# A change to a kernel

A Trainium2 kernel in raw Bass. Each change is traced through the code before it is run; then its result is given, and at the end why.

## The inputs

From the reference program:

~~~python
kernel_name = 'mk_adaln_d2_jaxref_r8_f45a03'
~~~

The reference program's inputs, by name, type and shape:

~~~text
L0_attn_data: float32 [1, 2048, 512]
L0_attn_mask: int32 [512, 512]
L0_attn_weight: float32 [512, 512]
L0_attn_bias: float32 [512]
L0_ffn_gate_w: float32 [1376, 512]
L0_ffn_up_w: float32 [1376, 512]
L0_ffn_down_w: float32 [512, 1376]
L0_ffn_gate_a: float32 [16, 512]
L0_ffn_gate_b: float32 [1376, 16]
L0_ffn_up_a: float32 [16, 512]
L0_ffn_up_b: float32 [1376, 16]
L0_ffn_down_a: float32 [16, 1376]
L0_ffn_down_b: float32 [512, 16]
L0_c: float32 [1, 512]
L0_wmod: float32 [512, 3072]
L1_attn_W_in: float32 [2048, 512]
L1_attn_conv_w: float32 [1024, 4]
L1_attn_conv_b: float32 [1024]
L1_attn_W_x: float32 [64, 1024]
L1_attn_W_dt: float32 [1024, 32]
L1_attn_b_dt: float32 [1024]
L1_attn_A_log: float32 [1024, 16]
L1_attn_D: float32 [1024]
L1_attn_W_out: float32 [512, 1024]
L1_ffn_base_W: float32 [512, 512]
L1_ffn_router_W: float32 [8, 512]
L1_ffn_lora_A: float32 [8, 512, 16]
L1_ffn_lora_B: float32 [8, 16, 512]
L1_c: float32 [1, 512]
L1_wmod: float32 [512, 3072]
~~~

## The kernel

This version passes the check below. Parts that the changes do not touch are left out, as marked.

~~~python
from contextlib import ExitStack
from concourse import mybir
F32 = mybir.dt.float32
F16 = mybir.dt.float16
I32 = mybir.dt.int32
U32 = mybir.dt.uint32
ALU = mybir.AluOpType
ACT = mybir.ActivationFunctionType
X = mybir.AxisListType.X
P = 128
T = 2048
D = 512
KD = D // P
HID = 1376
KH = -(-HID // P)
# ... lines 16 to 18 left out
CH = 256
# ... lines 20 to 25 left out
TAPS = 4
NE = 8
ER = NE * LORA
RA = NE + ER
# ... lines 30 to 67 left out
def build(nc, A, out):
    with ExitStack() as ctx:
        def sb(name, shape, dt=F32, c=ctx):
            return c.enter_context(nc.sbuf_tensor(name, shape, dt))
        def ps(name, shape, c):
            return c.enter_context(nc.psum_tensor(name, shape, F32))
        def sems(names, c=ctx):
            return {n: c.enter_context(nc.semaphore(n)) for n in names.split()}
        x2_dram = nc.dram_tensor("x2_scratch", (T, D), F32, kind="Internal").ap()
        bt_dram = nc.dram_tensor("bt_scratch", (NCH, 1, (NS + KC) * CH), F32, kind="Internal").ap()
        wi_h = sb("wi_h", [P, KD, 2 * DI], F16)
        wi_l = sb("wi_l", [P, KD, 2 * DI], F16)
        wo = sb("wo", [P, KI, D])
        ba_h = sb("ba_h", [P, KD, D], F16)
        ba_l = sb("ba_l", [P, KD, D], F16)
        lb = sb("lb", [P, D])
        wx = sb("wx", [P, KI, RDT + 2 * NS])
        ra_h = sb("ra_h", [P, KD, RA], F16)
        ra_l = sb("ra_l", [P, KD, RA], F16)
# ... lines 87 to 93 stand in the diff
        h_l = sb("h_l", [P, KD, CH], F16)
        x2 = sb("x2", [P, TT, D])
        taps = sb("taps", [P, KI, TAPS + 1])
# ... lines 97 to 109 stand in the diff
            g_h = sb("g_h", [P, KD, HID], F16, layer0)
            g_l = sb("g_l", [P, KD, HID], F16, layer0)
            u_h = sb("u_h", [P, KD, HID], F16, layer0)
            u_l = sb("u_l", [P, KD, HID], F16, layer0)
            d_h = sb("d_h", [P, KH, D], F16, layer0)
            d_l = sb("d_l", [P, KH, D], F16, layer0)
            mod0 = sb("mod0", [P, 2, D], F32, layer0)
            scale0 = sb("scale0", [P, 2, KD], F32, layer0)
            shift0 = sb("shift0", [P, 2, KD], F32, layer0)
            ga_bias = sb("ga_bias", [P, D], F32, layer0)
            W0 = {"w0_h": w0_h, "w0_l": w0_l, "g_h": g_h, "g_l": g_l, "u_h": u_h, "u_l": u_l, "d_h": d_h, "d_l": d_l,
                  "mod0": mod0, "scale0": scale0, "shift0": shift0, "ga_bias": ga_bias}
            W0.update(W)
            with ExitStack() as c:
                layer_0(nc, A, x2_dram, W0, c, sb, ps, sems)
        with ExitStack() as c:
            layer_1(nc, A, x2_dram, bt_dram, out, W, c, sb, ps, sems)
def products(pe, out, left, right, first=True, last=True):
    n = len(left)
    for k, ((lh, ll), (rh, rl)) in enumerate(zip(left, right)):
        pe.matmul(out, lh, rh, start=(first and k == 0), stop=False)
        pe.matmul(out, lh, rl, start=False, stop=False)
        mm = pe.matmul(out, ll, rh, start=False, stop=(last and k == n - 1))
    return mm
def layer_0(nc, A, x2_dram, W, c, sb, ps, sems):
# ... lines 135 to 137 left out
    x1r = W["x2"]
    scaled = sb("scaled", [P, D], F32, c)
    h1_h, h1_l = W["h_h"], W["h_l"]
    h2_h = sb("h2_h", [P, KD, CH], F16, c)
    h2_l = sb("h2_l", [P, KD, CH], F16, c)
    hid_h = sb("hid_h", [P, KH, CH], F16, c)
    hid_l = sb("hid_l", [P, KH, CH], F16, c)
    RING = 3
    sil = sb("sil", [P, RING, CH], F32, c)
    hT = sb("hT", [P, TT, KD, P], F32, c)
    hid = sb("hid", [P, RING, CH], F32, c)
    stats = sb("stats", [P, TT, 6], F32, c)
    mv = sb("mv", [P, TT, 2], F32, c)
    veps = sb("veps", [P, TT], F32, c)
    rstd = sb("rstd", [P, TT], F32, c)
    wm = sb("wm", [P, KD, D], F32, c)
    stage = sb("stage1", [P, 2048], F32, c)
    bsum = sb("bsum", [P, 2 * DI], F32, c)
    msum = sb("msum1", [P, 2, D], F32, c)
# ... lines 157 to 163 stand in the diff
    early = [flat(W[n]).bitcast(F32)[:, j * 2048:(j + 1) * 2048] for n in ("wi_h", "wi_l") for j in range(2)]
    early += [flat(hid_h).bitcast(F32), flat(hid_l).bitcast(F32)]
    wmod = [W["wo"][:, j * KD:(j + 1) * KD] for j in range(2)] + [wm[:]]
    b_f, b_s = bsum[0:6 * LORA, 0:HID], flat(W["ba_h"])[0:6 * LORA, 0:HID]
    a_f, a_s = stage[0:6 * LORA, 0:2 * D], W["lb"][0:6 * LORA, :].bitcast(F16)
    d_f = flat(wm)[0:LK, 0:HID + D]
    da_s, db_s = flat(W["ba_l"])[0:LK, 0:HID], flat(W["ba_h"])[0:LK, HID:HID + D]
    silu_cb = stage[:, 2 * D:3 * D].rearrange("p (k q) -> p k q", k=KD)
    mask_sum, mask_on, blk32 = gate1[:, 0:KD * NB], gate1[:, KD * NB:2 * KD * NB], gate1[:, P:2 * P]
    picked = scaled[:].rearrange("p (m q) -> p m q", q=P)
    ps_t = ps("ps_t", [P, TT, KD, P], c)
    ps_gu = ps("ps_gu", [P, 4, 2, CH], c)
    ps_o = ps("ps_o", [P, TT, D], c)
    S = sems("x_loaded xb_done stats_done aggr_done veps_done rstd_done norm_done hT_done t_mm t_hi t_lo "
             "lin_mm o_used x1_done x1r_done gu_mm sil_done hid_done hid_hi hid_lo down_mm x2_done "
             "wm_loaded wm_used st_loaded st_pre st_hi st_used prep_step prep_sum prep_mm prep_read "
# ... lines 180 to 189 left out
    mod_at = (mod_bank, ps_o[:, 1], turn_bank[1], mod_bank, mod_bank, turn_bank[0])
# ... lines 191 to 203 left out
    def pair(q):
        tiles = (2 * q, 2 * q + 1) if q < DPAIRS - 1 else (2 * q,)
        piece = (0, 0, 1, 1, 2, 3)[q]
        rows = hid_rows(tiles[0])
        at = (tiles[0] - down_tiles[piece][0]) * D
        slot = SLOT[NP + piece]
        return tiles, piece, rows, slice(at, at + len(tiles) * D), early[slot][0:rows, at:at + len(tiles) * D]
    def pair_part(t, q):
        tiles, _, rows, _, _ = pair(q)
        return t[0:rows, tiles[0]:tiles[-1] + 1].rearrange("p k n -> p (k n)")
# ... lines 214 to 218 left out
    ga, gb = W["mod0"][:, 0, :], W["mod0"][:, 1, :]
# ... lines 220 to 226 left out
    def _(sp):
# ... lines 228 to 244 left out
        def down_piece(j):
# ... lines 246 to 248 left out
            rows = hid_rows(a)
            src = A["down_w"][a * P:a * P + (b - a - 1) * P + rows, :]
# ... lines 251 to 253 left out
            else:
                sp.dma_start(early[SLOT[n]][0:rows, 0:D], src).then_inc(stage_in[SLOT[n]], 16)
        sp.dma_start(cvec[:], A["c"]).then_inc(S["cvec_loaded"], 16)
        sp.dma_start(xa[:], x_v[0]).then_inc(S["x_loaded"], 16)
        sp.dma_start(W["ident"][:], A["ident"]).then_inc(W["const_loaded"], 16)
        sp.dma_start(blk32, A["blk32"]).then_inc(W["const_loaded"], 16)
# ... lines 260 to 268 left out
        sp.dma_start(W["ga_bias"][:], A["bias"].to_broadcast([P, D])).then_inc(S["bias_loaded"], 16)
# ... lines 270 to 293 left out
        def prep(k):
# ... lines 295 to 310 left out
            if k == 5:
                staged(7, A["router_A"], KD * RA)
                staged(8, A["lora_B"], D)
            if k == 6:
                sp.wait_ge(S["st_used"], 9)
                sp.dma_start(stage[32:34, 0:DI], A["conv_row"].to_broadcast([2, DI])).then_inc(S["st_loaded"], 16)
        def chunk(k):
            sp.wait_ge(S["t_mm"], value(k, 4, 3))
            if k == LASTK:
                sp.wait_ge(W["x2_stored"], 16)
# ... lines 321 to 323 left out
        def store(k):
            sp.wait_ge(S["x2_done"], value(k, TT, 1))
            sp.dma_start(x2_v[k], x1r[:]).then_inc(W["x2_stored"], 16)
# ... lines 327 to 336 left out
        sp.dma_start(W["wx"][:], A["W_x"]).then_inc(W["wx_loaded"], 16)
        sp.dma_start(W["taps"][:], A["conv"]).then_inc(W["wx_loaded"], 16)
        sp.dma_start(W["d_vec"][:], A["D"]).then_inc(W["wx_loaded"], 16)
        sp.dma_start(W["expert"][:], A["expert"]).then_inc(W["wx_loaded"], 16)
# ... lines 341 to 346 left out
        sp.wait_ge(W["wx_loaded"], 16 * 4)
    @block.tensor
    def _(pe):
        pe.wait_ge(W["const_loaded"], 32)
# ... lines 351 to 361 left out
        def modulation(i):
# ... lines 363 to 370 left out
            if MODS[i] in (2, 5):
                for k in range(KD):
                    mm = pe.matmul(mod_at[i], silu_cb[:, k, :], w[:, k], start=(k == 0), stop=(k == KD - 1))
            else:
                for q in range(KD):
                    for k in range(KD):
                        mm = pe.matmul(mod_at[i][:, q:q + 1], w[:, k, q * P:(q + 1) * P], W["silu_c"][:, 0, k:k + 1],
                                       start=(k == 0), stop=(k == KD - 1))
            mm.then_inc(S["wmod_used"], 1)
        def lora(n):
# ... lines 381 to 389 left out
            for a in range(0, HID, D):
                b = min(HID, a + D)
                mm = pe.matmul(ps_lora[:, a:b], a_s[:, at:at + P], b_s[:, a:b], start=True, stop=True)
            mm.then_inc(S["lora_mm"], 1)
        def down_lora(q):
            tiles, _, rows, _, _ = pair(q)
# ... lines 396 to 401 left out
            for j, k in enumerate(tiles):
                mm = pe.matmul(ps_o[0:rows, j], da_s[:, k * P:k * P + rows], db_s, start=True, stop=True)
            mm.then_inc(S["lora_mm"], 1)
        def linear(n, first):
            for t in range(TT):
# ... lines 407 to 410 left out
                products(pe, ps_o[:, t], [(h1_h[:, k, tok], h1_l[:, k, tok]) for k in range(KD)],
                         [(W["w0_h"][:, k], W["w0_l"][:, k]) for k in range(KD)]).then_inc(S["lin_mm"], 1)
        def gate_up(k, m):
            rows = hid_rows(m)
            cols = slice(m * P, m * P + rows)
            if m == 0:
                pe.wait_ge(S["t_lo"], k * (2 * TT) + (TT + 2 * TT))
            pe.wait_ge(S["hid_done"], k * KH + (m + 1))
            dst = ps_gu[0:rows, m % 4]
            right = [(h2_h[:, i], h2_l[:, i]) for i in range(KD)]
            products(pe, dst[:, 0], [(W["g_h"][:, i, cols], W["g_l"][:, i, cols]) for i in range(KD)], right)
            products(pe, dst[:, 1], [(W["u_h"][:, i, cols], W["u_l"][:, i, cols]) for i in range(KD)], right)\
                .then_inc(S["gu_mm"], 1)
        def prep(k):
            srcs = {0: (msum[:, 0], msum[:, 1]), 1: (msum[:, 0],), 2: (msum[:, 0],), 3: (bsum[:, 0:D], bsum[:, D:2 * D]),
# ... lines 426 to 436 stand in the diff
            pe.wait_ge(S["o_used"], k * (2 * TT) + ((1 if last else 3) + t))
            tok = slice(t * P, (t + 1) * P)
            left = [(hid_h[0:hid_rows(m), m, tok], hid_l[0:hid_rows(m), m, tok]) for m in range(KH)]
            right = [(W["d_h"][0:hid_rows(m), m], W["d_l"][0:hid_rows(m), m]) for m in range(KH)]
            products(pe, ps_o[:, t], left[:early], right[:early], True, False)
            for m in range(early, KH):
                pe.wait_ge(S["hid_lo"], k * KH + (m + 1 + HID_LAG))
                mm = products(pe, ps_o[:, t], left[m:m + 1], right[m:m + 1], False, m == KH - 1)
            mm.then_inc(S["down_mm"], 1)
        pe.wait_ge(S["act_begun"], 1)
        modulation(0)
        turn(0)
        lora(G0)
        modulation(1)
        pe.wait_ge(S["dve_begun"], 2)
        pe.matmul(ps_o[:, 0, 0:KD * NB], blk32, mask_sum, start=True, stop=True).then_inc(S["mask_mm"], 1)
# ... lines 453 to 487 left out
    def _(act):
# ... lines 489 to 504 left out
        def silu(k, m):
            rows = hid_rows(m)
            act.wait_ge(S["gu_mm"], value(k, KH, m))
            act.wait_ge(S["hid_done"], k * KH + (m + GU_LAG - HID_LAG + 1))
            nc.scalar.activation(sil[0:rows, m % RING], ps_gu[0:rows, m % 4, 0], ACT.Silu, scale=1.0 / WS)\
              .then_inc(S["sil_done"], 1)
        def hidden_high(k, m):
            rows = hid_rows(m)
# ... lines 513 to 515 left out
            nc.scalar.activation(hid_h[0:rows, m], hid[0:rows, m % RING], ACT.Copy).then_inc(S["hid_hi"], 1)
# ... lines 517 to 525 left out
        def router_high():
            act.wait_ge(S["st_loaded"], 16 * 8)
            for j in range(KD):
                op = nc.scalar.activation(W["ra_h"][:, j], stage[:, j * RA:(j + 1) * RA], ACT.Identity, scale=scale1[:, 1, j:j + 1])
# ... lines 530 to 557 left out
        nc.scalar.activation(W["silu_c"][:], cvec[:], ACT.Silu).then_inc(S["act_begun"], 1)
# ... lines 559 to 566 left out
            high_part(n)
        act.wait_ge(S["mod_done"], 5)
        high(1, 1, h2_h)
        for n in range(U0, NP):
            high_part(n)
        act.wait_ge(S["d_loaded"], 16)
        nc.scalar.activation(da_s, d_f[:, 0:HID], ACT.Copy, scale=LS).then_inc(S["lora_hi"], 1)
        nc.scalar.activation(db_s, d_f[:, HID:], ACT.Copy, scale=LS).then_inc(S["lora_hi"], 1)
        for k in range(LASTK):
            gate_ups(k, False)
            high(k * 2 + 3, 1, h2_h)
        gate_ups(LASTK, True)
    @block.gpsimd
    def _(pool):
# ... lines 581 to 587 stand in the diff
        def low_part(n):
            pool.wait_ge(S["stage_hi"], n)
            _, _, cols, _, hi, lo = pieces[n]
            nc.gpsimd.tensor_tensor(lo, early[SLOT[n]][:, 0:cols], hi, ALU.subtract).then_inc(S["stage_lo_p"], 1)
        def down_low(q):
            pool.wait_ge(S["stage_hi"], NP + q)
            nc.gpsimd.tensor_tensor(pair_part(W["d_l"], q), pair(q)[4], pair_part(W["d_h"], q), ALU.subtract).then_inc(S["stage_lo_p"], 1)
        def add_bias(n):
            pool.wait_ge(S["x_loaded"], n * 16 + 16)
            pool.wait_ge(S["x1_done"], n * TT)
            nc.gpsimd.tensor_tensor(xb[:], xa[:], W["ga_bias"][:].unsqueeze(1).to_broadcast([P, TT, D]), ALU.add)\
              .then_inc(S["xb_done"], 1)
        def inv_std(e):
            pool.wait_ge(S["aggr_done"], e * TT + TT)
            nc.gpsimd.tensor_tensor(veps[:], mv[:, :, 1], W["epsilon"][:], ALU.add).then_inc(S["veps_done"], 1)
            pool.wait_ge(S["veps_done"], e + 1)
            nc.gpsimd.tensor_tensor(rstd[:], veps[:], W["mhalf"][:, 0:TT], ALU.pow).then_inc(S["rstd_done"], 1)
        def hidden_low(k, m):
            rows = hid_rows(m)
            pool.wait_ge(S["hid_hi"], value(k, KH, m))
            nc.gpsimd.tensor_tensor(hid_l[0:rows, m], hid[0:rows, m % RING], hid_h[0:rows, m], ALU.subtract)\
              .then_inc(S["hid_lo"], 1)
        def keep_x1(n, first):
            pool.wait_ge(S["x1_done"], n * TT + TT)
            if not first:
                pool.wait_ge(W["x2_stored"], n * 16)
            pool.sem_inc(W["met_pool"], 1)
# ... lines 615 to 636 left out
    def _(dve):
# ... lines 638 to 640 left out
        def statistics(e, src):
            for t in range(TT):
                nc.vector.bn_stats(stats[:, t], src[:, t]).then_inc(S["stats_done"], 1)
            for t in range(TT):
                dve.wait_ge(S["stats_done"], e * TT + (t + 1))
                dve.sem_inc(W["met_dve"], 1)
# ... lines 647 to 657 left out
        def hidden(k, m):
            rows = hid_rows(m)
            dve.wait_ge(S["sil_done"], value(k, KH, m))
            dve.wait_ge(S["hid_lo"], k * KH + (m + 1))
            nc.vector.scalar_tensor_tensor(hid[0:rows, m % RING], ps_gu[0:rows, m % 4, 1], 1.0 / WS,
                                           sil[0:rows, m % RING], ALU.mult, ALU.mult).then_inc(S["hid_done"], 1)
        def add_linear(n, first):
            for t in range(TT):
                dve.wait_ge(S["lin_mm"], n * TT + (t + 1))
                nc.vector.tensor_tensor(scaled[:], ps_o[:, t], ga, ALU.mult).then_inc(S["o_used"], 1)
# ... lines 668 to 675 left out
        def add_swiglu(k, t, last):
            dve.wait_ge(S["down_mm"], k * TT + (t + 1 + TT))
            nc.vector.tensor_tensor(scaled[:], ps_o[:, t], gb, ALU.mult).then_inc(S["o_used"], 1)
# ... lines 679 to 681 left out
            nc.vector.scalar_tensor_tensor(x1r[:, t], scaled[:], 1.0, x1r[:, t], ALU.mult, ALU.add,
                                           accum_out=W["x2_sum"][:, at:at + 1]).then_inc(S["x2_done"], 1)
# ... lines 684 to 695 left out
        def mod_sum(no, slot):
            dve.wait_ge(S["wm_loaded"], 16 * (no + 1))
            stepped(weighted_sum(msum[:, slot], [wm[:, k] for k in range(KD)], [W["silu_c"][:, 1, k:k + 1] for k in range(KD)]))
            dve.sem_inc(S["wm_used"], 1)
            dve.sem_inc(S["prep_sum"], 1)
        def diagonal(dst, src):
            stepped(nc.vector.tensor_tensor(picked, src, W["ident"][:].unsqueeze(1).to_broadcast([P, KD, P]), ALU.mult))
            stepped(nc.vector.tensor_reduce(dst, picked, X, ALU.add))
        def adaln(m, t):
            reads[0] += 1
            dve.wait_ge(S["prep_mm"], reads[0])
# ... lines 707 to 731 left out
        def wout(a):
            dve.wait_ge(S["st_loaded"], 16 * (5 + a))
            stepped(nc.vector.tensor_tensor(W["wo"][:, 4 * a:4 * a + 4], stage[:].rearrange("p (k n) -> p k n", n=D),
                                            gate1[:].unsqueeze(1).to_broadcast([P, 4, D]), ALU.mult))
            dve.sem_inc(S["st_used"], 1)
        def in_bias():
            for t in range(TT):
                reads[0] += 1
                dve.wait_ge(S["prep_mm"], reads[0])
                diagonal(W["b_in"][:, t * KD:(t + 1) * KD], ps_t[:, t])
                dve.sem_inc(S["prep_read"], 1)
        def split_row(dst, src, high, scale=WS):
# ... lines 744 to 746 left out
        def gate_bias():
            reads[0] += 2
            dve.wait_ge(S["prep_mm"], reads[0])
            split_row(W["gb"], ps_t[0:2].rearrange("p t k q -> p (t k q)"), scaled[0:2].bitcast(F16))
            dve.sem_inc(S["prep_read"], 2)
        def base_times():
            dve.wait_ge(S["st_loaded"], 16 * 7)
            v = stage[:].rearrange("p (k n) -> p k n", n=D)
            nc.vector.tensor_tensor(v, v, gate1[:].unsqueeze(1).to_broadcast([P, KD, D]), ALU.mult).then_inc(S["st_pre"], 1)
        def split_low(no, high, low, w):
            dve.wait_ge(S["st_hi"], no)
            for k in range(KD):
                op = nc.vector.scalar_tensor_tensor(low[:, k], stage[:, k * w:(k + 1) * w], scale1[:, 1, k:k + 1], high[:, k],
                                                    ALU.mult, ALU.subtract)
            stepped(op)
        def row_sum(dst, w):
            stepped(weighted_sum(dst, [stage[:, k * w:(k + 1) * w] for k in range(KD)], [shift1[:, 1, k:k + 1] for k in range(KD)]))
            dve.sem_inc(S["st_used"], 1)
            dve.sem_inc(S["prep_sum"], 1)
# ... lines 766 to 771 stand in the diff
            if k == 0:
                if m == 3:
                    mod_sum(0, 0)
                if m == 6:
                    mod_sum(1, 1)
                if m == 10:
                    adaln(0, 0)
                    adaln(1, 1)
            if k in (1, 2):
                if m == 2:
                    mod_sum(k + 1, 0)
                if m in (3, 9):
                    win_low(2 * (k - 1) + (m == 9))
                if m in (5, 10):
# ... lines 786 to 801 left out
            if k == 5:
                if m == 2:
                    base_times()
                if m == 5:
                    split_low(KD + 1, W["ba_h"], W["ba_l"], D)
                if m == 6:
                    row_sum(msum[:, 0], D)
                if m == 9:
                    split_low(KD + 2, W["ra_h"], W["ra_l"], RA)
                if m == 10:
                    row_sum(msum[:, 1, 0:RA], RA)
                    row_bias(W["bb"], 64, D)
            if k == 6:
                if m == 3:
                    dve.wait_ge(S["st_loaded"], 16 * 9)
# ... lines 817 to 823 stand in the diff
            if k == 7 and m == 6:
                dve.wait_ge(W["wx_loaded"], 16 * 4)
                stepped(nc.vector.tensor_scalar(W["taps"][:], W["taps"][:], 0.5, None, ALU.mult))
            if k == 7 and m == 10:
                gate_bias()
        def adaln_0(i):
            m = MODS[i]
            dve.wait_ge(S["wmod_used"], i + 1)
            src = mod_at[i]
            if m in (2, 5):
                dst = W["mod0"][:, m // 3, :]
                stepped(nc.vector.tensor_scalar(scaled[:], src, 0.0, 2.0, ALU.is_ge, ALU.mult))
                stepped(nc.vector.tensor_copy(dst, src))
                stepped(nc.vector.scalar_tensor_tensor(dst, dst, -1.0, dst, ALU.mult, ALU.max))
# ... lines 838 to 845 left out
            nc.vector.scalar_tensor_tensor(low, src, LS, low, ALU.mult, ALU.subtract).then_inc(S["lora_split"], 1)
        def add_lora(n):
            dve.wait_ge(stage_in[SLOT[n]], slot_use(n))
            dve.wait_ge(S["lora_mm"], n if n == G0 else n - 1)
            st = early[SLOT[n]][:, 0:HID]
            nc.vector.scalar_tensor_tensor(st, st, WS, ps_lora[:, 0:HID], ALU.mult, ALU.add).then_inc(S["stage_pre"], 1)
        def low_part(n):
            dve.wait_ge(S["stage_hi"], n)
            _, _, cols, _, hi, lo = pieces[n]
            nc.vector.tensor_tensor(lo, early[SLOT[n]][:, 0:cols], hi, ALU.subtract).then_inc(S["stage_lo"], 1)
        def add_down_lora(q):
            tiles, piece, rows, _, st = pair(q)
            n = NP + piece
            dve.wait_ge(stage_in[SLOT[n]], slot_use(n))
# ... lines 860 to 865 stand in the diff
        statistics(0, xa)
        dve.wait_ge(S["act_begun"], 2)
        normalise(0, xa)
        lora_low(1, a_s[4 * LORA:6 * LORA, :], a_f[4 * LORA:6 * LORA, :])
        lora_low(2, b_s[2 * LORA:4 * LORA, :], b_f[2 * LORA:4 * LORA, :])
        adaln_0(0)
        dve.wait_ge(stage_in[0], 16)
        nc.vector.tensor_reduce(mask_sum, early[0].bitcast(I32).rearrange("p (b w) -> p b w", w=32), X, ALU.add).then_inc(S["dve_begun"], 1)
        adaln_0(1)
        dve.wait_ge(S["mask_mm"], 1)
        nc.vector.tensor_scalar(mask_on, ps_o[:, 0, 0:KD * NB], 0.0, None, ALU.is_gt).then_inc(S["dve_begun"], 1)
        dve.wait_ge(S["dve_begun"], 3)
        dve.sem_inc(S["stage_lo"], 1)
# ... lines 879 to 881 left out
        nc.vector.scalar_tensor_tensor(blocks, blocks, WS, mask_on.unsqueeze(2).to_broadcast([P, KD * NB, 32]), ALU.mult, ALU.mult)\
# ... lines 883 to 890 left out
        nc.vector.scalar_tensor_tensor(W["ga_bias"][:], W["mod0"][:, 0, :], WS, W["ga_bias"][:], ALU.mult, ALU.mult).then_inc(W["bias_done"], 1)
        dve.wait_ge(W["bias_done"], 1)
        nc.vector.tensor_tensor(xb[:], xb[:], W["ga_bias"][:].unsqueeze(1).to_broadcast([P, TT, D]), ALU.add).then_inc(S["xb_done"], 1)
# ... lines 894 to 938 left out
def layer_1(nc, A, x2_dram, bt_dram, out, W, c, sb, ps, sems):
    xa = sb("xn", [P, TT, D], F32, c)
    x3, h3_h, h3_l = W["x2"], W["h_h"], W["h_l"]
    taps, d_vec, expert = W["taps"], W["d_vec"], W["expert"]
# ... lines 943 to 950 left out
    h4_h = sb("h4_h", [P, KD, CH], F16, c)
    h4_l = sb("h4_l", [P, KD, CH], F16, c)
# ... lines 953 to 985 left out
    minus = sb("minus", [P, P], F16, c)
    nmr = sb("nmr", [P, TT], F32, c)
    rl = sb("rl", [P, TT, RA], F32, c)
    top = sb("top", [P, TT, 8], F32, c)
    top_at = sb("top_at", [P, TT, 8], U32, c)
    at = sb("at", [P, TT, 2], F32, c)
# ... lines 992 to 1000 left out
    ps_m = ps("ps_m", [P, 2, D], c)
    ps_s = ps("ps_s", [P, D], c)
    ps_o = ps("ps_o1", [P, D], c)
    S = sems("w1_loaded begun made diag_more aneg_done "
             "xa_loaded x3_loaded nms_a nms_b aggr_a veps_a rstd_a nm_a nmr_a norm_a "
             "stats_b aggr_b veps_b rstd_b nm_b nmr_b norm_b "
             "t3_mm t3_hi t3_lo gate_mm gate_th gate_sg x_mm xw_done conv_pe tanh_done u_done wx_mm ss_in ss_mm pad_done "
# ... lines 1008 to 1013 left out
    b_in = (S["b_0"], S["b_1"], S["b_2"], S["b_3"])
# ... lines 1015 to 1039 left out
    def x_bank(m, first=False):
        if first:
            return (ps_m[:, 0], ps_m[:, 1], ps_s, ps_h[:, 0], ps_h[:, 1])[m % 5][:, 0:CH]
        return ps_m[:, m % 3, 0:CH] if m % 3 < 2 else ps_s[:, 0:CH]
# ... lines 1044 to 1047 left out
    def dt_bank(m):
        return ps_m[:, m // 2 % 2, m % 2 * CH:(m % 2 + 1) * CH]
    def gate_bank(m, first):
        if first and m in (2, 3):
            return (ps_o, ps_s)[m - 2][:, 0:CH]
        return ps_m[:, m // 2 % 2, m % 2 * CH:(m % 2 + 1) * CH]
    def gate_pair(m):
        return ps_m[:, m // 2 % 2].rearrange("p (k t) -> p k t", k=2)
    def base_bank(t):
        return ps_s if t else ps_o
    def mid_bank(n):
        return ps_s[:, 0:TT * P] if n is None else ps_m[:, 0, 0:TT * P]
    def wx_bank(first):
        return (ps_o if first else ps_m[:, 1])[0:RDT + 2 * NS, 0:CH]
    def t3_bank(t):
        return ps_m[:, 0] if t else ps_s[:]
# ... lines 1064 to 1067 left out
    def _(sp):
# ... lines 1069 to 1074 left out
        def spread_b(n, first):
# ... lines 1076 to 1078 left out
            for q in range(4):
                if not first:
                    sp.wait_ge(S["dbu_done"], (n - 1) * STEPS + (NS + BQ * q + BQ))
                sp.dma_start(b_all[:, BQ * q:BQ * q + BQ, :],
                             bt_dram[n][:, BQ * q * CH:(BQ * q + BQ) * CH].to_broadcast([P, BQ * CH])
                             .rearrange("p (s t) -> p s t", s=BQ)).then_inc(b_in[q], 16)
                if q == 0:
                    if not first:
                        sp.wait_ge(S["hc_done"], n * (NDG * KC))
                    sp.dma_start(c_all[:], bt_dram[n][:, NS * CH:].to_broadcast([P, KC * CH])
# ... lines 1089 to 1107 left out
        sp.wait_ge(W["x2_stored"], 16 * NCH)
# ... lines 1109 to 1123 left out
    def _(pe):
# ... lines 1125 to 1129 left out
        def turn_in(n, t, dst, t_mm, norm, last=False):
# ... lines 1131 to 1141 left out
        def turn_in_b(p, t):
            pe.wait_ge(*((S["t4_lo"], p * TT + 1) if t else (S["x3_done"], p * TT + TT)))
            turn_in(p, t, ps_o, S["t4_mm"], S["norm_b"])
# ... lines 1145 to 1151 left out
        def x_tile(n, m, first):
# ... lines 1153 to 1167 left out
            products(pe, x_bank(m, first), [(W["wi_h"][:, k, cols], W["wi_l"][:, k, cols]) for k in range(KD)], h3)\
                .then_inc(S["x_mm"], 1)
        def gate_tile(n, m, first=False):
            if first and m > 1:
                if m == 3:
                    take_s(S["gate_sg"], 4)
            elif m == 0:
                pe.wait_ge(S["u_done"], n * KI + (KI - 1))
            elif m == 2:
                pe.wait_ge(S["dt_abs"], n * KI + KI)
            elif m == 4:
                pe.wait_ge(S["dt_abs"], n * KI + KI - 2)
                if n > 1:
                    pe.wait_ge(S["mid_in"], n - 1)
            elif m == 6:
                pe.wait_ge(S["dt_abs"], n * KI + KI)
                pe.wait_ge(S["gate_sg"], n * KI + 4)
# ... lines 1185 to 1191 stand in the diff
                pe.wait_ge(S["gate_sg"], n * KI + 2)
            if m > 2 and m % 2 == 0:
                pe.wait_ge(S["dt_abs"], n * KI + (m - 2))
            pe.matmul(dt_bank(m), w_dt[:, m * P:(m + 1) * P], tsb[:], start=True, stop=True)\
                .then_inc(S["dt_mm"], 1)
        def wx(n):
            pe.wait_ge(S["u_done"], n * KI + KI)
            for k in range(KI):
                mm = pe.matmul(wx_bank(False), W["wx"][:, k], u[:, k, :], start=(k == 0), stop=(k == KI - 1))
            mm.then_inc(S["wx_mm"], 1)
        def wx_first(k):
            pe.wait_ge(S["u_done"], k + 1)
            mm = pe.matmul(wx_bank(True), W["wx"][:, k], u[:, k, :], start=(k == 0), stop=(k == KI - 1))
            if k == KI - 1:
                mm.then_inc(S["wx_mm"], 1)
        def turn_ss(n):
            take_s(S["ssn_done"], n * 2 + 2)
            pe.wait_ge(S["ss_in"], n + 1)
            pe.sem_inc(W["met_pe"], 1)
            for t in range(TT):
                tr = pe.transpose(ps_s[:, t * 64:(t + 1) * 64], ss_t[:, t * P:(t + 1) * P], W["ident"][0:64, 0:64])
            tr.then_inc(S["ss_mm"], 1)
        def turn_tsb(n):
            take_s(S["b0_done"], n + 1)
            pe.sem_inc(W["met_pe"], 1)
            for t in range(TT):
                pe.transpose(ps_s[0:RDT + NS + KC, t * P:(t + 1) * P], ssn[:, t, 0:RDT + NS + KC], W["ident"][:])
            pe.matmul(ps_s[:, CH:CH + NS], W["ident"][:, 0:1].to_broadcast([P, P]), ssn[:, 0, RDT:RDT + NS], start=True, stop=True)\
                .then_inc(S["tsb_mm"], 1)
        def convolve(n, m, first=False):
            pe.wait_ge(S["xw_done"], n * (3 * KI) + (3 * m + 3))
            if first:
                pe.wait_ge(*((S["made"], MADE_DIAG[m]) if m < DG else (S["diag_more"], ((m - DG) // 2 + 1) * TAPS)))
            elif n == 1 and m == 1:
                pe.wait_ge(S["made"], MADE_DIAG[3])
# ... lines 1227 to 1233 stand in the diff
            for t in range(TT):
                for j in range(DG):
                    tr = pe.matmul(ps_h[:, t, j * P:(j + 1) * P], ab[:, g * DG + j, t * P:(t + 1) * P], W["ident"][:], is_transpose=True,
                                   start=False, stop=False, skip_group_check=True)
            tr.then_inc(S["init_done"], 1)
        def add_h(i, s, first):
            begin, last = s % NS == 0, s % NS == KC - 1
            pe.wait_ge(S["hc_done"], on_pool_before(i, s) + 1)
            for t in range(TT):
                if begin and not (first and s == 0):
                    pe.wait_ge(S["hT_used"], added_at(i, s - 1, t) if s else added_at(i - 1, STEPS - 1, t))
                for j in range(DG):
                    tr = pe.matmul(ps_h[:, t, j * P:(j + 1) * P], h[:, s % RING, j, t * P:(t + 1) * P], W["ident"][:],
                                   is_transpose=True, start=(begin and j == 0), stop=last, skip_group_check=True)
# ... lines 1248 to 1269 left out
        def out_projection(p, q, first=False):
# ... lines 1271 to 1278 left out
            for k in (2 * part, 2 * part + 1):
                mm = pe.matmul(ps_o[:], y[:, k, tok], W["wo"][:, k], start=(k == 0), stop=(k == KI - 1))
            if part == 3:
                mm.then_inc(S["wo_mm"], 1)
        def out_projection_last(part, t):
            if part == 0 and t == 0:
                pe.wait_ge(S["gate_sg"], NCH * KI)
            if t == 0 or part > 1:
                pe.wait_ge(S["y_done"], value(LASTC, KI // 2, part))
            tok = slice(t * P, (t + 1) * P)
            for k in (2 * part, 2 * part + 1):
                mm = pe.matmul(ps_m[:, t], y[:, k, tok], W["wo"][:, k], start=(k == 0), stop=(k == KI - 1))
            if part == 3:
                mm.then_inc(S["wo_mm"], 1)
        def experts_last():
            for t in range(TT):
# ... lines 1295 to 1301 stand in the diff
                pe.matmul(ps_m[:, t], mid_t[:, t], W["lb"][:], start=False, stop=True).then_inc(S["base_mm"], 1)
        def router(p, last=False):
            for t in range(TT):
                if last:
                    pe.wait_ge(S["t4_lo"], p * TT + (t + 1))
                    if t == 0:
                        pe.wait_ge(S["out_done"], p * TT)
# ... lines 1309 to 1315 stand in the diff
                take_s(S["mid_in"], p + 1)
            else:
                pe.wait_ge(S["dt_abs"], n * KI + KI - 2)
            pe.wait_ge(S["mid_done"], p + 1)
            for t in range(TT):
                tr = pe.transpose(mid_bank(n)[:, t * P:(t + 1) * P], mid[:, t, :], W["ident"][:])
            tr.then_inc(S["mid_mm"], 1)
        def experts(p, q):
            t, part = q // 2, q % 2
            tok = slice(t * P, (t + 1) * P)
            left = [(h4_h[:, k, tok], h4_l[:, k, tok]) for k in range(KD)]
            right = [(W["ba_h"][:, k], W["ba_l"][:, k]) for k in range(KD)]
            if part == 0:
                if t == 0:
                    pe.wait_ge(S["rl_done"], p + 1)
                else:
                    take_s(S["out_done"], value(p, TT, 1))
# ... lines 1333 to 1339 stand in the diff
            pe.matmul(base_bank(t)[:], ident_ws[:], x3[:, t], start=False, stop=False)
        def lora(p, t):
            pe.wait_ge(S["mid_in"], p + 1)
            pe.matmul(base_bank(t)[:], mid_t[:, t], W["lb"][:], start=False, stop=True).then_inc(S["base_mm"], 1)
        def iteration(i, p, n, first, second):
            for s in range(STEPS):
                st = s % NS
                if st == JOIN_AT + 1:
                    turn_h(i, s - 2)
                elif st == JOIN_AT + 2:
                    turn_h(i, s - 1)
                elif st > JOIN_AT + 2:
                    turn_h(i, s)
                if first:
# ... lines 1354 to 1371 left out
                for t in at_slot(T4_AT, s) if p is not None else ():
                    take_high(p, t, ps_o, h4_h, S["t4_hi"], S["t4_mm"])
# ... lines 1374 to 1477 left out
    def _(act):
# ... lines 1479 to 1531 left out
        def low(done, t, mm, lo, dst, src):
            act.wait_ge(mm, done)
            nc.scalar.activation(dst[:, :, t * P:(t + 1) * P], src.rearrange("p (k q) -> p k q", k=KD), ACT.Copy)\
              .then_inc(lo, 1)
        def high(done, t, mm, hi, dst, src):
            act.wait_ge(mm, done)
            nc.scalar.activation(dst[:, :, t * P:(t + 1) * P], src.rearrange("p (k q) -> p k q", k=KD), ACT.Copy)\
              .then_inc(hi, 1)
        def x_in(n, m, first):
# ... lines 1541 to 1546 left out
            bias = W["b_in"][:, m:m + 1]
            nc.scalar.activation(xw[:, m % 2, TAPS - 1:], x_bank(m, first), ACT.Identity, scale=1.0 / WS, bias=bias)\
              .then_inc(S["xw_done"], 1)
            act.wait_ge(S["xw_done"], n * (3 * KI) + (3 * m + 1))
            nc.scalar.activation(hist[:, m], x_bank(m, first)[:, CH - TAPS + 1:CH], ACT.Identity, scale=1.0 / WS, bias=bias)\
              .then_inc(S["xw_done"], 1)
        def x_tanh(n, m, first):
# ... lines 1554 to 1563 left out
            nc.scalar.activation(th[:, m % 2], u[:, m] if first and on_dve(m) else x_bank(m, first), ACT.Tanh).then_inc(S["tanh_done"], 1)
        def gate_tanh(i, m):
            act.wait_ge(S["gate_mm"], value(i, KI, m + 1))
# ... lines 1567 to 1571 left out
        def gate_tanh_first(m):
            act.wait_ge(S["gate_mm"], value(0, KI, m))
            act.wait_ge(S["gate_sg"], 2)
            nc.scalar.activation(th[:, m % 2], gate_bank(m, True), ACT.Tanh, scale=0.5 / WS).then_inc(S["gate_th"], 1)
        def dt_abs(n, m, first=False):
# ... lines 1577 to 1583 left out
            two = ps_m[:, m // 2 % 2].rearrange("p (k t) -> p k t", k=2)
# ... lines 1585 to 1595 left out
        def d_u(n, g):
            act.wait_ge(S["dt_done"], n * 2 + (g + 1))
            for j in range(DG):
                m = g * DG + j
                op = nc.scalar.activation(ab[:, m], u[:, m], ACT.Copy, scale=d_vec[:, m:m + 1])
            op.then_inc(S["du_done"], 1)
        def ss_in(n, first=False):
# ... lines 1603 to 1613 left out
        def router_in(p):
            act.wait_ge(S["ra_mm"], p + 1)
            nc.scalar.activation(rl[:].rearrange("p t w -> p (t w)"), ps_o[:, 0:TT * RA], ACT.Copy, scale=1.0 / WS)\
# ... lines 1617 to 1634 left out
        def base_out(p, t):
            act.wait_ge(S["base_mm"], value(p, TT, t))
            nc.scalar.activation(x3[:, t], base_bank(t)[:], ACT.Copy, scale=1.0 / WS).then_inc(S["out_done"], 1)
# ... lines 1638 to 1648 left out
        def others(i, p, n, first, s):
# ... lines 1650 to 1697 left out
            if p is not None:
                for t in T4_AT.get(s, ()):
                    high(p * 4 + 2 * t + 1, t, S["t4_mm"], S["t4_hi"], h4_h, ps_o[:])
                for t in at_slot(T4_AT, s):
                    low(p * 4 + 2 * t + 2, t, S["t4_mm"], S["t4_lo"], h4_l, ps_o[:])
# ... lines 1703 to 1741 left out
        nc.scalar.activation(nms_a[:], W["x2_sum"][:], ACT.Copy, scale=-1.0 / (D * ROOT)).then_inc(S["nms_a"], 1)
# ... lines 1743 to 1781 left out
    def _(pool):
        def db(i, s, first):
            g, st = s // NS, s % NS
            if st % BQ == 0 and g == 0:
                pool.wait_ge(b_in[st // BQ], i * 16 + 16)
# ... lines 1787 to 1790 left out
            nc.gpsimd.tensor_tensor(dbu[:, s % AHEAD, :, 1:], dtu[:, :, 1:],
                                    b_all[:, st, 1:].unsqueeze(1).to_broadcast([P, DG, CH - 1]), ALU.mult).then_inc(S["dbu_done"], 1)
# ... lines 1793 to 1800 left out
        def first_inputs(n, g):
            pool.wait_ge(S["dtu_done"], n * 2 + (g + 1))
            pool.wait_ge(S["b0_done"], n + 1)
            pool.sem_inc(W["met_pool"], 1)
            steps = slice(g * NS, (g + 1) * NS)
            op = nc.gpsimd.tensor_tensor(fold[:, steps, :], dtu[:, :, 0].unsqueeze(1).to_broadcast([P, NS, DG]),
                                         b0[:].unsqueeze(2).to_broadcast([P, NS, DG]), ALU.mult)
# ... lines 1808 to 1814 left out
        def weigh_h(i, s):
# ... lines 1816 to 1818 left out
            nc.gpsimd.tensor_tensor(h[:, s % RING], h[:, s % RING], c_all[:, s % NS, :].unsqueeze(1).to_broadcast([P, DG, CH]),
                                    ALU.mult).then_inc(S["hc_done"], 1)
        def inv_std_last(t):
            one = slice(t, t + 1)
            pool.wait_ge(S["aggr_b"], LASTC * TT + (t + 1))
            nc.gpsimd.tensor_tensor(veps[:, one], mv[:, t, 1:2], W["epsilon"][:, one], ALU.add).then_inc(S["veps_b"], 1)
# ... lines 1825 to 1830 left out
        def inv_std(n, aggr, var, nms, ve, rs, nm_done, nmr_done):
            pool.wait_ge(aggr, n * TT + TT)
            nc.gpsimd.tensor_tensor(veps[:], var[:], W["epsilon"][:], ALU.add).then_inc(ve, 1)
# ... lines 1834 to 1844 left out
        def rms_pow(n):
            pool.wait_ge(S["ms_done"], n * 2 + 2)
            pool.sem_inc(W["met_pool"], 1)
# ... lines 1848 to 1851 left out
        def dt_add(n, g, first=False):
# ... lines 1853 to 1860 left out
        def weigh(p):
            pool.wait_ge(S["weigh_step"], p * 6 + 1)
            pool.wait_ge(S["e2_done"], p * 4 + 4)
            pool.sem_inc(W["met_pool"], 1)
            for t in range(TT):
                for b in range(2):
                    nc.gpsimd.tensor_scalar(wd[:, b, t], expert[:], at[:, t, b:b + 1], w12[:, b, t:t + 1],
# ... lines 1868 to 1871 left out
            nc.gpsimd.tensor_tensor(mid.rearrange("p t (e r) -> p t e r", e=NE),
                                    rl[:, :, NE:].rearrange("p t (e r) -> p t e r", e=NE),
                                    wd[:, 0].unsqueeze(3).to_broadcast([P, TT, NE, LORA]), ALU.mult).then_inc(S["mid_done"], 1)
# ... lines 1875 to 1912 left out
        for m in (4, 6, 5, 7):
            for tap in range(TAPS):
                nc.gpsimd.tensor_scalar(diag_t[:, m, tap], W["ident"][:], taps[:, m, tap:tap + 1], None, ALU.mult)\
# ... lines 1916 to 1927 left out
    def _(dve):
# ... lines 1929 to 1964 left out
        def make_u(n, m, first=False):
# ... lines 1966 to 1968 left out
            nc.vector.scalar_tensor_tensor(u[:, m], th[:, m % 2], 1.0, u[:, m] if first and on_dve(m) else x_bank(m, first), ALU.add, ALU.mult).then_inc(S["u_done"], 1)
        def convolve_first(m):
            dve.wait_ge(S["xw_done"], 3 * m + 3)
            done = MADE_CONV[m] - TAPS
            nc.vector.tensor_scalar(u[:, m], xw[:, 1, 0:CH], taps[:, m, 0:1], taps[:, m, TAPS:TAPS + 1], ALU.mult, ALU.add)\
              .then_inc(S["made"], 1)
            for tap in range(1, TAPS):
                dve.wait_ge(S["made"], done + tap)
                nc.vector.scalar_tensor_tensor(u[:, m], xw[:, 1, tap:tap + CH], taps[:, m, tap:tap + 1], u[:, m], ALU.mult, ALU.add)\
                  .then_inc(S["made"], 1)
        def diagonals(m):
            for tap in range(TAPS):
                nc.vector.tensor_scalar(diag_t[:, m, tap], W["ident"][:], taps[:, m, tap:tap + 1], None, ALU.mult)\
# ... lines 1982 to 1990 left out
        def mean_squares(n):
            dve.wait_ge(S["sq_done"], n * 2 + 2)
            dve.sem_inc(W["met_dve"], 1)
# ... lines 1994 to 1996 left out
        def rms_apply(n):
            dve.wait_ge(S["rms_done"], n + 1)
            wide = ps_s[:, 0:TT * 64].rearrange("p (t w) -> p t w", t=TT)
            nc.vector.tensor_tensor(ssn[:, :, 0:RDT], wide[:, :, 0:RDT], rms[:, :, 0:1].to_broadcast([P, TT, RDT]), ALU.mult)\
              .then_inc(S["ssn_done"], 1)
            for t in range(TT):
                op = nc.vector.tensor_tensor(ssn[:, t, RDT:].rearrange("p (b s) -> p b s", b=2),
                                             wide[:, t, RDT:].rearrange("p (b s) -> p b s", b=2),
                                             rms[:, t, 1:3].unsqueeze(2).to_broadcast([P, 2, NS]), ALU.mult)
            op.then_inc(S["ssn_done"], 1)
        def weigh_last():
# ... lines 2008 to 2011 left out
            dve.sem_inc(W["met_dve"], 1)
            for t in range(TT):
                for b in range(2):
                    nc.vector.tensor_scalar(wd[:, b, t], expert[:], at[:, t, b:b + 1], None, ALU.is_equal).then_inc(S["weigh_step"], 1)
# ... lines 2016 to 2022 left out
            nc.vector.tensor_tensor(wd[:], wd[:], w12[:].unsqueeze(3).to_broadcast([P, 2, TT, NE]), ALU.mult)\
# ... lines 2024 to 2027 left out
            nc.vector.tensor_tensor(mid.rearrange("p t (e r) -> p t e r", e=NE),
                                    rl[:, :, NE:].rearrange("p t (e r) -> p t e r", e=NE),
                                    wd[:, 0].unsqueeze(3).to_broadcast([P, TT, NE, LORA]), ALU.mult).then_inc(S["mid_done"], 1)
# ... lines 2031 to 2039 left out
        def add_out_projection(p, t):
            dve.wait_ge(S["wo_mm"], value(p, TT, t))
            dve.wait_ge(S["x3_loaded"], p * 16 + 16)
            nc.vector.scalar_tensor_tensor(x3[:, t], ps_o[:], 1.0, x3[:, t], ALU.mult, ALU.add,
                                           accum_out=x3_sum[:, t:t + 1]).then_inc(S["x3_done"], 1)
        def choose(p):
            dve.wait_ge(S["rl_done"], p + 1)
            dve.sem_inc(W["met_dve"], 1)
            for t in range(TT):
                nc.vector.max(top[:, t], rl[:, t, 0:NE]).then_inc(S["top_done"], 1)
            for t in range(TT):
                dve.wait_ge(S["top_done"], p * TT + (t + 1))
                dve.sem_inc(W["met_dve"], 1)
# ... lines 2053 to 2125 left out
        for t in range(TT):
# ... lines 2127 to 2129 left out
            nc.vector.tensor_tensor(x3[:, t], ps_m[:, t], x3[:, t], ALU.add).then_inc(S["x3_done"], 1)
# ... lines 2131 to 2133 left out
            dve.sem_inc(W["met_dve"], 1)
# ... lines 2135 to 2139 left out
        for t in range(TT):
            dve.wait_ge(S["base_mm"], value(LASTC, TT, t))
            nc.vector.scalar_tensor_tensor(x3[:, t], ps_m[:, t], 1.0 / WS, x3[:, t], ALU.mult, ALU.add).then_inc(S["out_done"], 1)
def kernel(**inputs):
# ... lines 2144 to 2146 left out
    I = {k: np.asarray(v) for k, v in inputs.items()}
# ... lines 2148 to 2153 left out
    for at in (0, 2 * LORA, 4 * LORA):
        lora_d[at:at + LORA, 0:HID] = I["L0_ffn_down_a"]
        lora_d[at:at + LORA, HID:] = I["L0_ffn_down_b"].T
    arrays = {
# ... lines 2158 to 2175 left out
        "blk32": np.kron(np.eye(P // 32, dtype=np.float32), np.ones((32, 32), np.float32)),
        "expert": np.tile(np.arange(NE, dtype=np.float32), (P, 1)),
# ... lines 2178 to 2192 left out
~~~

## The check

Each version is built for the chip and then run in the instruction-level simulator with its race detector on. The run must end, and the outputs must be finite and agree with the reference within bounds. A version can fail by a data race, a semaphore race, a deadlock, NaN or inf, wrong values, a read of memory that it has not written, or a refusal by the build. The simulator fills memory that was never written with NaN and refuses most reads of bytes that still belong to an earlier tile.

## Change 1, to the kernel above

~~~diff
--- before.py
+++ after.py
@@ -87,7 +87,7 @@
         ident = sb("ident", [P, P])
         mhalf = sb("mhalf", [P, 8])
         epsilon = sb("epsilon", [P, TT])
-        ones = sb("ones", [P, CH], F16)
+        sel = sb("sel", [P, 2 * CH + P], F16)
         b_in = sb("b_in", [P, KI])
         silu_c = sb("silu_c", [P, 2, KD])
         h_h = sb("h_h", [P, KD, CH], F16)
@@ -97,13 +97,12 @@
         d_vec = sb("d_vec", [P, KI])
         expert = sb("expert", [P, NE])
         rows = sb("rows", [P, DI], F16)
-        rb = sb("rb", [2, RA], F16)
         x2_sum = sb("x2_sum", [P, NCH * TT])
         W = {"wi_h": wi_h, "wi_l": wi_l, "wo": wo, "ba_h": ba_h, "ba_l": ba_l, "lb": lb,
              "wx": wx, "ra_h": ra_h, "ra_l": ra_l, "ident": ident, "mhalf": mhalf,
-             "epsilon": epsilon, "ones": ones, "b_in": b_in, "silu_c": silu_c, "h_h": h_h, "h_l": h_l, "x2": x2,
-             "taps": taps, "d_vec": d_vec, "expert": expert, "gb": rows[0:2, :], "cb": rows[32:34, :], "bb": rows[64:66, 0:D], "rb": rb[:], "x2_sum": x2_sum}
-        W.update(sems("const_loaded wx_loaded mhalf_set bias_done x2_stored met_dve met_pe met_pool"))
+             "epsilon": epsilon, "sel": sel, "rows": rows, "b_in": b_in, "silu_c": silu_c, "h_h": h_h, "h_l": h_l, "x2": x2,
+             "taps": taps, "d_vec": d_vec, "expert": expert, "gb": rows[0:2, :], "cb": rows[32:34, :], "bb": rows[64:66, 0:D], "rb": rows[64:66, D:D + RA], "x2_sum": x2_sum}
+        W.update(sems("const_loaded wx_loaded mhalf_set sel_set bias_done x2_stored met_dve met_pe met_pool"))
         with ExitStack() as layer0:
             w0_h = sb("w0_h", [P, KD, D], F16, layer0)
             w0_l = sb("w0_l", [P, KD, D], F16, layer0)
@@ -157,7 +156,7 @@
     gate1 = sb("gate1", [P, D], F32, c)
     scale1 = sb("scale1", [P, 2, KD], F32, c)
     shift1 = sb("shift1", [P, 2, KD], F32, c)
-    all_one = sb("all_one", [P, P], F32, c)
+    all_one = sb("all_one", [P, 1], F32, c)
     cvec = sb("cvec", [P, 2, KD], F32, c)
     def flat(t):
         return t[:].rearrange("p k n -> p (k n)")
@@ -426,11 +425,11 @@
                     4: (msum[:, 0], msum[:, 1]), 5: (msum[:, 0],), 6: (msum[:, 1, 0:RA],),
                     7: (bsum[:, 2 * D:3 * D], bsum[:, 3 * D:])}[k]
             pe.wait_ge(S["prep_sum"], prep_before(min(k, LASTK - 1) + 1))
-            pe.wait_ge(W["mhalf_set"], 5)
+            pe.wait_ge(W["mhalf_set"], 4)
             pe.wait_ge(*((S["t_lo"], (2 * NCH + 2) * TT) if k == LASTK else (S["hT_done"], (2 * k + 3) * TT)))
             for t, src in enumerate(srcs):
                 dst = ps_t[:, t].rearrange("p k q -> p (k q)")[:, 0:src.shape[-1]]
-                pe.matmul(dst, all_one[:], src, start=True, stop=True).then_inc(S["prep_mm"], 1)
+                pe.matmul(dst, all_one[:].to_broadcast([P, P]), src, start=True, stop=True).then_inc(S["prep_mm"], 1)
         def down(k, t, last):
             early = KH - 3
             pe.wait_ge(S["hid_lo"], k * KH + (early + HID_LAG))
@@ -581,7 +580,6 @@
         nc.gpsimd.memset(W["mhalf"][:, 0:3 * TT], -0.5).then_inc(W["mhalf_set"], 1)
         nc.gpsimd.memset(W["mhalf"][:, 3 * TT:], -1.0).then_inc(W["mhalf_set"], 1)
         nc.gpsimd.memset(W["epsilon"][:], LN_EPS).then_inc(W["mhalf_set"], 1)
-        nc.gpsimd.memset(W["ones"][:], 1.0).then_inc(W["mhalf_set"], 1)
         nc.gpsimd.memset(all_one[:], 1.0).then_inc(W["mhalf_set"], 1)
         pool.wait_ge(W["mhalf_set"], 4)
         pool.sem_inc(S["hid_lo"], HID_LAG)
@@ -766,6 +764,7 @@
         def row_bias(dst, lo, w):
             reads[0] += 1
             dve.wait_ge(S["prep_mm"], reads[0])
+            dve.wait_ge(W["sel_set"], 5)
             split_row(dst, ps_t[lo:lo + 2, 0].rearrange("p k q -> p (k q)")[:, 0:w], scaled[lo:lo + 2].bitcast(F16)[:, 0:w])
             dve.sem_inc(S["prep_read"], 1)
         def prep(k, m):
@@ -817,7 +816,7 @@
                     stepped(nc.vector.scalar_tensor_tensor(W["lb"][:], stage[:, 0:D], 2.0 * WS, gate1[:], ALU.mult, ALU.mult))
                     dve.sem_inc(S["st_used"], 1)
                 if m == 10:
-                    row_bias(W["rb"], 0, RA)
+                    row_bias(W["rb"], 64, RA)
             if k == 7 and m == 3:
                 dve.wait_ge(S["st_loaded"], 16 * 10)
                 split_row(W["cb"], stage[32:34, 0:DI], scaled[32:34].bitcast(F16), 0.5)
@@ -860,6 +859,11 @@
             dve.wait_ge(S["lora_mm"], 2 * KD + q + 1)
             nc.vector.scalar_tensor_tensor(st, st, WS, ps_o[0:rows, 0:len(tiles)].rearrange("p t n -> p (t n)"), ALU.mult, ALU.add)\
               .then_inc(S["stage_pre"], 1)
+        nc.vector.memset(W["sel"][:].bitcast(F32), 0.0).then_inc(W["sel_set"], 1)
+        nc.vector.memset(W["rows"][:].bitcast(F32), 0.0).then_inc(W["sel_set"], 1)
+        dve.wait_ge(W["sel_set"], 2)
+        for j in range(3):
+            nc.vector.memset(W["sel"][32 * j:32 * j + 2, j * CH:min((j + 1) * CH, 2 * CH + P)], 1.0).then_inc(W["sel_set"], 1)
         dve.wait_ge(S["act_begun"], 1)
         nc.vector.tensor_copy(silu_cb, W["silu_c"][:, 0, :].unsqueeze(2).to_broadcast([P, KD, P])).then_inc(S["dve_begun"], 1)
         dve.wait_ge(S["x_loaded"], 16)
@@ -1185,7 +1189,7 @@
             cols = slice(DI + m * P, DI + (m + 1) * P)
             dst = gate_bank(m, first)
             products(pe, dst, [(W["wi_h"][:, k, cols], W["wi_l"][:, k, cols]) for k in range(KD)], h3, True, False)
-            pe.matmul(dst, W["gb"][:, m * P:(m + 1) * P], W["ones"][0:2, :], start=False, stop=True).then_inc(S["gate_mm"], 1)
+            pe.matmul(dst, W["rows"][:, m * P:(m + 1) * P], W["sel"][:, 0:CH], start=False, stop=True).then_inc(S["gate_mm"], 1)
         def dt_tile(n, m, first=False):
             if m == 0:
                 pe.wait_ge(S["tsb_done"], n + 1)
@@ -1227,7 +1231,7 @@
                 pe.wait_ge(S["diag_more"], DG * TAPS)
             for tap in range(TAPS):
                 pe.matmul(x_bank(m, first), diag_t[:, m, tap], xw[:, m % 2, tap:tap + CH], start=(tap == 0), stop=False)
-            pe.matmul(x_bank(m, first), W["cb"][:, m * P:(m + 1) * P], W["ones"][32:34, :], start=False, stop=True)\
+            pe.matmul(x_bank(m, first), W["rows"][:, m * P:(m + 1) * P], W["sel"][:, CH:2 * CH], start=False, stop=True)\
                 .then_inc(S["conv_pe"], 1)
         def init_acc(i, g):
             pe.wait_ge(S["du_done"], i * NDG + (g + 1))
@@ -1295,7 +1299,7 @@
                 tok = slice(t * P, (t + 1) * P)
                 products(pe, ps_m[:, t], [(h4_h[:, k, tok], h4_l[:, k, tok]) for k in range(KD)],
                          [(W["ba_h"][:, k], W["ba_l"][:, k]) for k in range(KD)], True, False)
-                pe.matmul(ps_m[:, t], W["ones"][64:66, 0:P], W["bb"], start=False, stop=False)
+                pe.matmul(ps_m[:, t], W["sel"][:, 2 * CH:], W["rows"][:, 0:D], start=False, stop=False)
             turn_mid(LASTC, None)
             pe.wait_ge(S["mid_in"], NCH)
             for t in range(TT):
@@ -1309,7 +1313,7 @@
                 tok = slice(t * P, (t + 1) * P)
                 products(pe, ps_o[:, t * RA:(t + 1) * RA], [(h4_h[:, k, tok], h4_l[:, k, tok]) for k in range(KD)],
                          [(W["ra_h"][:, k], W["ra_l"][:, k]) for k in range(KD)], True, False)
-                mm = pe.matmul(ps_o[:, t * RA:(t + 1) * RA], W["ones"][0:2, 0:P], W["rb"], start=False, stop=True)
+                mm = pe.matmul(ps_o[:, t * RA:(t + 1) * RA], W["sel"][:, 2 * CH:], W["rows"][:, D:D + RA], start=False, stop=True)
             mm.then_inc(S["ra_mm"], 1)
         def turn_mid(p, n):
             if n is None:
@@ -1333,7 +1337,7 @@
                 products(pe, base_bank(t)[:], left[:2], right[:2], True, False)
                 return
             products(pe, base_bank(t)[:], left[2:], right[2:], False, False)
-            pe.matmul(base_bank(t)[:], W["ones"][64:66, 0:P], W["bb"], start=False, stop=False)
+            pe.matmul(base_bank(t)[:], W["sel"][:, 2 * CH:], W["rows"][:, 0:D], start=False, stop=False)
         def tokens(p, t):
             if p == 0:
                 pe.wait_ge(S["nms_a"], 2)
~~~

### Trace

1. Hunks in order.
 - h1: `ones` [P, CH] F16 becomes `sel` [P, 2*CH+P] F16.
 - h2: `rb` [2, RA] goes. `W["rb"]` is now `rows[64:66, D:D+RA]`. `W` gains `sel`, `rows` and a semaphore `sel_set`.
 - h3: `all_one` shrinks to [P, 1].
 - h4: the PE wait on `mhalf_set` goes from 5 to 4, and the prep matmul takes a broadcast stationary.
 - h5: the Pool memset of `ones` is removed.
 - h6: `row_bias` gains a wait `sel_set` >= 5.
 - h7: `row_bias(W["rb"], 0, RA)` uses base 64.
 - h8: five DVE memsets with `sel_set`.
 - h9 to h13: the gate, convolution, experts_last, router and experts bias matmuls contract over 128 partitions of `rows` and `sel`, not 2.

2. Space. `sel` takes 1280 bytes per partition against 512 for `ones`. The old `rb` took 2*RA bytes; `b_s` uses 6*LORA partitions, so LORA is at most 21 and RA at most 8+168=176. Growth shared by both layers is therefore at most 768 bytes, less `rb`. In layer 0 `all_one` returns 508 bytes. Layer 1 keeps the growth, a few hundred bytes. Its total cannot be formed from the printed lines.

3. Do the bands of `sel` match the rows? `for j in range(3)`, partitions `32*j:32*j+2`, columns `j*CH:min((j+1)*CH, 640)`:
 - j=0: partitions 0-1, columns 0:256.
 - j=1: partitions 32-33, columns 256:512.
 - j=2: partitions 64-65, columns 512:640, since min(768, 640)=640.
 All else is zero from the first memset. The starts 0, 32 and 64 match `gb`, `cb` and `bb`.

4. Does `rb` fit inside `rows`, clear of its neighbours? `bb` is `rows[64:66, 0:512]` and `rb` starts at column 512. `gate_bias` fills `gb` from `ps_t[0:2]`, TT*KD*P = 2*4*128 = 1024 columns, so DI is 1024. D+RA is at most 688, inside the row. The gb and cb writes are on partitions 0-1 and 32-33. No overlap.

5. The gate product by hand, m=0, 3, 7: stationary `rows[:, m*P:(m+1)*P]` [128,128], moving `sel[:, 0:CH]` [128,256]. Out[q, t] = sum over p of rows[p, mP+q]*sel[p, t]. Only p=0 and 1 have ones, so the result is the high plus low gb, as before. At m=4 the columns 512:640 on partitions 64-65 hold `rb`, multiplied by zero. The last slice ends at 1024. The output stays [128,256], in the same bank as before.

6. Convolution: `sel[:, CH:2*CH]` is one only on partitions 32-33, which gives cb. Experts: stationary `sel[:, 2*CH:]` [128,128] is one on 64-65, moving `rows[:, 0:D]` 512 wide, which gives bb on all 128 tokens and fills one bank of 512 fp32. Router: moving `rows[:, D:D+RA]` gives rb with the same stationary. All five keep their start and stop flags, so the accumulation groups are unchanged. Both operands are F16 and start at partition 0.

7. Can zero times something become NaN? All 128 partitions of `rows` are now read. `nc.vector.memset(W["rows"][:].bitcast(F32), 0.0)` writes 512 fp32 words per partition, the full 1024 halves. `sel` as F32 is 320 words, also full. The live rows hold finite scaled biases that the passing version multiplied by one anyway. The unwritten-memory suspicion closes on the two memsets.

8. Could the rows memset erase a bias, or race with its write? It is issued at the head of the DVE stream. The visible writers are `row_bias(W["bb"], 64, D)` at k=5, m=10; `row_bias(W["rb"], ...)` at k=6, m=10; then cb at k=7, m=3 and gb at k=7, m=10. The Vector page warns that one engine's order is not enough for a read after a write; for this write after a write a wait is the safe course. `dve.wait_ge(W["sel_set"], 5)` stands before the first `split_row`. Five is the sum of 2+3 increments, so all memsets have completed. The cb and gb writes come later on the same queue and inherit that wait. Whether lines 786 to 801 write `rows` earlier cannot be seen.

9. Band memsets over the zero memset: `dve.wait_ge(W["sel_set"], 2)` is met only by the two zero memsets, as the other three are issued after the wait. The three bands are disjoint. No ambiguous increment, and no cycle, since the DVE waits only on its own earlier work.

10. PE in layer 1 reads `sel` and all of `rows`. No PE wait on `sel_set` exists. The gate matmul now also reads cb, bb and rb, written on DVE in layer 0. Is anything ordering them? DVE has waited for 5 before k=5 m=10 ends. Layer 1 reuses memory that `layer0` and its inner stack release, and previously read `gb`, `cb`, `bb` and `rb` across the same boundary with no PE wait printed. The last write, gb, was already read by the first gate tile. All other rows writes are earlier in the DVE stream than gb, and no printed layer 1 line writes `rows`. The boundary itself lies in left-out lines, but any order that covers the completed gb covers the DVE work behind it.

11. `mhalf_set`: the Pool issues mhalf, mhalf, epsilon and all_one, totalling 4. PE waits for 4, so `all_one` is written first. The Pool's own `wait_ge(..., 4)` now covers all its memsets. A leftover 5 would hang; the only printed one is changed.

12. `all_one[:].to_broadcast([P, P])` has a zero free step and dim 0 one row per partition. Its value at [p, q] is 1.0, so out[q, n] still sums src over p. The same form is in `turn_tsb` with `ident[:, 0:1]` in fp32; as an operand it is a start plus a step and count, which the SBUF page of the Trainium skill describes.

13. `row_bias(W["rb"], 64, RA)` at k=6: prep(6) uses `(msum[:, 1, 0:RA],)`, and the all-one stationary puts the sum on all partitions, so `ps_t[64:66, 0]` equals what [0:2] held. `scaled[64:66]` is scratch. Source, scratch and destination share base 64, exactly as the bb call does at k=5, so `split_row` (body left out) already works at that base with w=512.

14. Names: every printed use of `W["ones"]` is replaced (gate, convolution, experts_last, router, experts). `sel`, `rows` and `sel_set` reach layer 0 through `W0.update(W)`. The memsets go to SBUF on DVE at aligned starts; the F32 bitcast needs 4-byte alignment and an even width: 640 and 1024 are even.

15. Weighing: no fault was found. The riskiest new access is the full-height read of `rows`, closed by the full memset together with `dve.wait_ge(W["sel_set"], 5)` before the first row write. Residual risks are layer 1 space and unseen lines. The forecast is that the version passes.

Verdict before the run: it passes the check (chance of passing: 88 in 100).

### Result

The version passed the check.

## Why change 1 passed

A near version failed with a data race:

~~~text
RaceCondition: Serialization hazard (Pool instruction with Q7 core 2 writing SBUF partitions 32-47 then Pool instruction with Q7 core 0 writing SBUF partitions 32-47): the earlier instruction is Pool instruction #10 and engine Pool is only synchronized with Pool instructions through #9 when the current instruction issues; two Q7 cores both reading, or both writing, the same 16 SBUF partitions at the same time can corrupt data and hang the Pool engine (seen on trn2 hardware). Make the Pool engine wait for the earlier instruction's completion before it issues the current one.
Earlier instruction:
[cut]
~~~

From that version to this one (the hunks that bear on the fault; one other is left out):

~~~diff
--- before.py
+++ after.py
@@ -582,9 +582,5 @@
         nc.gpsimd.memset(W["epsilon"][:], LN_EPS).then_inc(W["mhalf_set"], 1)
         nc.gpsimd.memset(all_one[:], 1.0).then_inc(W["mhalf_set"], 1)
-        nc.gpsimd.memset(W["sel"][:], 0.0).then_inc(W["mhalf_set"], 1)
-        nc.gpsimd.memset(W["rows"][:], 0.0).then_inc(W["mhalf_set"], 1)
-        pool.wait_ge(W["mhalf_set"], 5)
-        for j in range(3):
-            nc.gpsimd.memset(W["sel"][32 * j:32 * j + 2, j * CH:min((j + 1) * CH, 2 * CH + P)], 1.0).then_inc(W["mhalf_set"], 1)
+        pool.wait_ge(W["mhalf_set"], 4)
         pool.sem_inc(S["hid_lo"], HID_LAG)
         def low_part(n):
@@ -769,5 +765,5 @@
             reads[0] += 1
             dve.wait_ge(S["prep_mm"], reads[0])
-            dve.wait_ge(W["mhalf_set"], 6)
+            dve.wait_ge(W["sel_set"], 5)
             split_row(dst, ps_t[lo:lo + 2, 0].rearrange("p k q -> p (k q)")[:, 0:w], scaled[lo:lo + 2].bitcast(F16)[:, 0:w])
             dve.sem_inc(S["prep_read"], 1)
@@ -864,4 +860,9 @@
             nc.vector.scalar_tensor_tensor(st, st, WS, ps_o[0:rows, 0:len(tiles)].rearrange("p t n -> p (t n)"), ALU.mult, ALU.add)\
               .then_inc(S["stage_pre"], 1)
+        nc.vector.memset(W["sel"][:].bitcast(F32), 0.0).then_inc(W["sel_set"], 1)
+        nc.vector.memset(W["rows"][:].bitcast(F32), 0.0).then_inc(W["sel_set"], 1)
+        dve.wait_ge(W["sel_set"], 2)
+        for j in range(3):
+            nc.vector.memset(W["sel"][32 * j:32 * j + 2, j * CH:min((j + 1) * CH, 2 * CH + P)], 1.0).then_inc(W["sel_set"], 1)
         dve.wait_ge(S["act_begun"], 1)
         nc.vector.tensor_copy(silu_cb, W["silu_c"][:, 0, :].unsqueeze(2).to_broadcast([P, KD, P])).then_inc(S["dve_begun"], 1)
~~~

The easiest place to break is the set-up of `sel`, where whole-tile zeroing is followed by bands starting at partitions 0, 32 and 64. In this version DVE issues all five memsets. `dve.wait_ge(W["sel_set"], 2)` holds the bands until both zero memsets complete, and `dve.wait_ge(W["sel_set"], 5)` stands before the `row_bias` writes.

The near version issued them on Pool. Its `mhalf_set` had six increments before the bands, but the wait was `pool.wait_ge(W["mhalf_set"], 5)`, so the sixth memset, of `rows`, was uncovered. The message gives the same picture: Pool instruction #10 is unfinished while Pool is synchronized through #9. It does not name the tensors; likely #10 is the `rows` memset and the later one is the band with j=1. A memset starting at 0 puts core 2 on partitions 32-47; one starting at 32 puts core 0 there.

The rule is the message's: two Q7 cores must not both write the same 16 partitions at once, whatever the bytes. The GPSIMD page supports it only in part: consecutive Pool instructions are no barrier between cores. The four Pool memsets left at this point all start at partition 0 and span all 128 partitions (the two of `mhalf` each take part of its columns), and `pool.wait_ge(W["mhalf_set"], 4)` covers all of them. VectorE has no Q7 cores.

The trace in hindsight. The forecast was right. Steps 8 and 9 decided it: 2+3 increments on `sel_set`, waits at 2 and 5. Step 11 counted the Pool memsets correctly (4) but treated only completion; no step asked whether two Q7 cores could meet on one block of 16 partitions, the hazard that moving the memsets to DVE avoids. Step 10 rested on left-out lines for the order between layers, step 2 for layer 1 space, step 13 for the body of `split_row`, and step 8 left lines that might write `rows` early. The pass settles space and finds no race or wrong value there in the simulator; it settles nothing about the chip.

To carry over. When Pool memsets of whole tiles are followed by Pool memsets starting at another partition, count every earlier increment and make the wait cover the last one, even if it writes a different tensor.
